# A change to a kernel

A Trainium2 kernel in raw Bass. Each change is traced through the code before it is run; then its result is given, and at the end why.

## The inputs

From the reference program:

~~~python
kernel_name = 'mk_adaln_ffn_d2_seqx_r8_b864f3'
~~~

The reference program's inputs, by name, type and shape:

~~~text
x: float32 [32, 128, 128]
cond_1024: float32 [32, 128]
L0_cond_W_z: float32 [128, 128]
L0_cond_U_z: float32 [128, 128]
L0_cond_C_z: float32 [128, 128]
L0_cond_b_z: float32 [128]
L0_cond_W_r: float32 [128, 128]
L0_cond_U_r: float32 [128, 128]
L0_cond_C_r: float32 [128, 128]
L0_cond_b_r: float32 [128]
L0_cond_W: float32 [128, 128]
L0_cond_U: float32 [128, 128]
L0_cond_C: float32 [128, 128]
L0_cond_b: float32 [128]
L0_ffn_rW: float32 [128, 8]
L0_ffn_rb: float32 [8]
L0_ffn_W1: float32 [8, 128, 512]
L0_ffn_b1: float32 [8, 512]
L0_ffn_W2: float32 [8, 512, 128]
L0_ffn_b2: float32 [8, 128]
L0_ffn_sW1: float32 [2, 128, 512]
L0_ffn_sb1: float32 [2, 512]
L0_ffn_sW2: float32 [2, 512, 128]
L0_ffn_sb2: float32 [2, 128]
L1_cond_Wq1: float32 [128, 128]
L1_cond_bq1: float32 [128]
L1_cond_Wq2: float32 [128, 128]
L1_cond_bq2: float32 [128]
L1_cond_Wk1: float32 [128, 128]
L1_cond_bk1: float32 [128]
L1_cond_Wk2: float32 [128, 128]
L1_cond_bk2: float32 [128]
L1_cond_Wv: float32 [256, 128]
L1_cond_bv: float32 [128]
L1_cond_alpha: float32 []
L1_ffn_wg: float32 [128, 8]
L1_ffn_fc1_w: float32 [8, 512, 128]
L1_ffn_fc1_b: float32 [8, 512]
L1_ffn_fc2_w: float32 [8, 512, 128]
L1_ffn_fc2_b: float32 [8, 128]
L1_ffn_ln_gamma: float32 [128]
L1_ffn_ln_beta: float32 [128]
~~~

## The kernel

This version passes the check below. Parts that the changes do not touch are left out, as marked.

~~~python
from contextlib import ExitStack
import numpy as np
import concourse.bass as bass
from concourse import mybir
F32 = mybir.dt.float32
F32R = mybir.dt.float32r
U32 = mybir.dt.uint32
ALU = mybir.AluOpType
ACT = mybir.ActivationFunctionType
AX = mybir.AxisListType
P = 128
B, T = 32, 128
# ... lines 13 to 19 left out
STEPS = 8
CH = STEPS * B
# ... lines 22 to 27 left out
ROWW = P + 1
# ... lines 29 to 63 left out
def planned_halves():
    at = {}
    first = min(c for kind, i, c in JOBS) + 2
    for c in range(NCH - 1):
        for q, u in enumerate(shared_units(c)):
            at[2 * STEPS * (c + 1) + SHARED_HALF + (2 * q if c + 1 < first else q)] = u
    for j, (kind, i, c) in enumerate(JOBS):
        if c <= NCH - 3:
            k = j - min(v for v in range(NJ) if JOBS[v][2] == c)
            for hb in range(HB):
                at[2 * STEPS * (c + 2) + TILE_HALF + HB * k + hb] = ("m", j, hb)
    return at
HALVES = planned_halves()
AFTER = [HALVES[x] for x in sorted(HALVES) if x >= 2 * STEPS * NCH]
# ... lines 78 to 82 left out
class Slots:
    def __init__(self):
# ... lines 85 to 87 left out
        for c in range(NCH):
            for hf in range(2 * STEPS):
                self.scan[s] = (c * STEPS + hf // 2, hf % 2)
                self.chunk_half[s] = (c, hf)
                if 2 * STEPS * c + hf in HALVES:
                    self.place(s, HALVES[2 * STEPS * c + hf])
# ... lines 94 to 137 left out
    def slot_of(self, c, hf):
        return next(s for s, x in self.chunk_half.items() if x == (c, hf))
    def is_last(self, u):
        kind, a, q = self.units[u]
        return q == NSH * HB - 1 if kind == "s" else q % HB == HB - 1
    def is_first(self, u):
        kind, a, q = self.units[u]
        return q == 0 if kind == "s" else q % HB == 0
PLAN = Slots()
NU0 = len(PLAN.units)
def hi_on_act(u):
    return PLAN.first_slot[u] >= PLAN.slot_of(NCH, 0)
HIDDEN_DONE = [sum(2 if hi_on_act(v) else 1 for v in range(u + 1)) for u in range(NU0)]
def w1_turns():
    out = []
    for s in range(PLAN.n):
        if s in PLAN.cols:
            out.append(("t", PLAN.cols[s]))
        if s in PLAN.first:
            out.append(("u", PLAN.first[s]))
    return out
W1_TURNS = w1_turns()
W1_TURN = {x: v for v, x in enumerate(W1_TURNS)}
def events(s):
    return PLAN.chunk_half.get(s, (None, None))
def sessions():
    out = [("x", 0), ("cond", 0)]
    for s in range(PLAN.n):
        c, hf = events(s)
        if c is not None:
            if c == 0 and hf == 2:
                out.append(("vec", 0))
            if c >= 1 and hf == times(c)["gates"]:
                out.append(("gates", c - 1))
            if c >= 1 and hf == times(c)["rows"]:
                out.append(("rows", c - 1))
            if c >= 1 and hf == times(c)["count"]:
                out.append(("rank", c - 1))
            if c < NCH - 1 and hf == 9:
                out.append(("x", c + 1))
    return out
SESSIONS = sessions()
BEFORE = {x: SESSIONS[i - 1] for i, x in enumerate(SESSIONS) if i}
PIECES = [(e, k) for e in range(NE0) for k in range(2)]
# ... lines 182 to 188 stand in the diff
RANK_STEPS, PICK_STEPS, NUMBER_STEPS, LAST_STEPS = 4, 6, 5, 6
def build(nc, d, out):
    with ExitStack() as ctx:
        def sb(name, shape, dt=F32):
            return ctx.enter_context(nc.sbuf_tensor(name, shape, dt))
        def sem(name):
            return ctx.enter_context(nc.semaphore(name))
        bank = [ctx.enter_context(nc.psum_tensor(f"bank{i}", [P, 512], F32)) for i in range(8)]
        moe_rows = nc.dram_tensor("moe_rows", (MOE_ROWS, RW), F32, kind="Internal").ap()
        moe_out = nc.dram_tensor("moe_out", (TOPK * N, P), F32, kind="Internal").ap()
        slots = nc.dram_tensor("slot_rows", (SLOT_ROWS, ROWW), F32, kind="Internal").ap()
        results = nc.dram_tensor("result_rows", (TOPK * N, P), F32, kind="Internal").ap()
        ident = sb("ident", [P, P])
        identr = sb("identr", [P, P], F32R)
        vecs = sb("vecs", [P, P])
        vecT = sb("vecT", [P, NVEC])
        iota8 = sb("iota8", [P, E])
        condT = sb("condT", [P, B])
        xT = sb("xT", [P, N])
        x1T = sb("x1T", [P, N])
        wide = sb("wide", [P, B * ROWW])
        w_all = sb("w_all", [P, NE0 * SW], F32R)
        w_hi, w_lo = w_all[:, 0:NE0 * 2 * H], w_all[:, NE0 * 2 * H:2 * NE0 * 2 * H]
        raw = [sb(f"raw{i}", [P, 2 * H]) for i in range(2)]
        alphaT = sb("alphaT", [P, B])
        firsts = sb("firsts", [P, E])
        starts_u = sb("starts_u", [1, E], U32)
        gates_all = sb("gates_all", [P, B * TOPK])
        g_f = [sb(f"g_f{i}", [P, 512]) for i in range(2)]
        g_all = sb("g_all", [P, 10 * H], F32R)
        g_hi = [g_all[:, i * H:(i + 1) * H] for i in (0, 1, 2, 6)]
        g_lo = [g_all[:, i * H:(i + 1) * H] for i in (3, 4, 5, 7)]
        beta_b = sb("beta_b", [P, P])
        alph = sb("alph", [B, 1]); s1 = sb("s1", [B, 4]); a1 = sb("a1", [B, P]); e1 = sb("e1", [B, P])
        a1_pe = sem("a1_pe"); a1_dve = sem("a1_dve"); a1_act = sem("a1_act")
        wv1 = sb("wv1", [P, P]); bvc = sb("bvc", [P, 1]); wg = sb("wg", [P, E]); att_in = sem("att_in")
        hs = [sb(f"hs{i}", [P, GRP * ROWW]) for i in range(2)]
        posi = sb("posi", [P, B * TOPK], U32)
        hid_ready = sem("hid_ready"); pos_ready = sem("pos_ready"); sent_rows = sem("sent_rows")
        wts_in = [sem("wts_in0"), sem("wts_in1")]
        hid_rows = wide[:].rearrange("p (b c) -> p b c", c=ROWW)
        def dispatch(gp, last_slot, g):
            gp.wait_ge(hid_ready, g + 1)
            gp.wait_ge(pos_ready, g + 1)
# ... lines 233 to 245 left out
def mm3(pe, out, a_hi, a_lo, b_hi, b_lo, start, stop):
    pe.matmul(out, a_hi, b_hi, start=start, stop=False, skip_group_check=True)
    pe.matmul(out, a_hi, b_lo, start=False, stop=False, skip_group_check=True)
    return pe.matmul(out, a_lo, b_hi, start=False, stop=stop, skip_group_check=True)
def phase_scan(nc, d, m):
    bank, ident, identr, vecs, vecT = m["bank"], m["ident"], m["identr"], m["vecs"], m["vecT"]
    condT, xT, x1T, wide, w_all, raw, hs = (m[k] for k in ("condT", "xT", "x1T", "wide", "w_all", "raw", "hs"))
# ... lines 253 to 256 left out
    with ExitStack() as ctx:
        def sb(name, shape, dt=F32):
            return ctx.enter_context(nc.sbuf_tensor(name, shape, dt))
# ... lines 260 to 266 left out
        uh = sb("uh", [P, 3 * P])
# ... lines 268 to 278 left out
        kept = sb("kept", [P, B])
        hh = sb("hh", [P, B])
        zhh = sb("zhh", [P, B])
        sbias = sb("sbias", [P, 1])
        rw = sb("rw", [P, E])
        rbb = sb("rbb", [P, E])
        lg = sb("lg", [P, CT * E])
        mx = sb("mx", [P, CT * 8])
        ix = sb("ix", [P, CT * 8], U32)
        ixf = sb("ixf0", [P, CT * 2])
        dlt = sb("dlt", [P, CT])
        th = sb("th", [P, CT])
        mask = sb("mask0", [P, CT * 2 * E])
        mask_b = sb("mask_b", [P, CT * E], BF16)
        lowtri_b = sb("lowtri0_b", [P, P], BF16)
        ones_b = sb("ones0_b", [P, P], BF16)
        run = sb("run0", [P, E])
        loc = sb("loc0", [P, CT * E])
        sel = sb("sel0", [P, CT * 2 * E])
        rank = sb("rank0", [P, CT * 2])
        posf = sb("posf", [P, CT * 2])
        pos_all = sb("pos_all", [P, NCH * CT * 2], U32)
        p128 = sb("p128", [P, 1])
        quarter = [sb(f"quarter{i}", [P, 1]) for i in range(4)]
        number_kq = sb("number_kq", [P, CT * TOPK])
        number = sb("number", [P, CT * TOPK])
        rem = sb("rem", [P, E])
        pick_tab = sb("pick_tab", [P, 3 * E])
        picked = sb("picked", [P, 3 * E])
        most = sb("most", [P, 1])
        pick_er = sb("pick_er", [P, 2])
        tile_er = sb("tile_er", [P, 2 * ND], U32)
        spare_rows = sb("spare_rows", [P, E])
        steps_k = sb("steps_k", [P, N // CH])
        whole = raw[1][:, 780:780 + E * N // CH]
        whole_n = sb("whole_n", [P, E])
        skip_s = sb("skip_s", [P, E])
        skip_d = sb("skip_d", [P, ND - SURE])
        slot_i = sb("slot_i", [P, CT])
        beyond = sb("beyond", [P, CT])
        last_rows = sb("last_rows", [P, E])
        last_rows_u = sb("last_rows_u", [P, E], U32)
        tag_to = sb("tag_to", [P, NJ * CT], U32)
        tag_share = sb("tag_share", [P, NJ * CT])
        dw = [sb(f"dw{i}", [P, SW], F32R)[:] for i in range(DW - 1)] + [m["g_all"][:, 6 * H:10 * H]]
        db = [sb(f"db{i}", [P, HB + 1]) for i in range(DW)]
# ... lines 325 to 330 stand in the diff
        hrow = [raw[i][:, 0:CT * TOPK * RW].rearrange("p (k q c) -> p k q c", q=TOPK, c=RW) for i in range(2)]
        lowtri, condr, vb = raw[0][:, 544:544 + P], raw[0][0:B + 3, 672:672 + P], raw[0][:, 800:800 + 3 * B]
        zrows = raw[1][:, 520:520 + CT * RW]
        xr = [wide[:, i * CT * RW:(i + 1) * CT * RW].rearrange("p (k c) -> p k c", c=RW) for i in range(XR)]
        at = XR * CT * RW
        yT = [wide[:, at + i * CH:at + (i + 1) * CH] for i in range(2)]
        at += 2 * CH
        yrow = [wide[:, at + i * CH:at + (i + 1) * CH] for i in range(YR)]
        at += YR * CH
        yg = [[a[:, 0:GRP * P] for a in hs]] + [[wide[:, at + (2 * i + q) * GRP * P:at + (2 * i + q + 1) * GRP * P] for q in range(TOPK)] for i in range(YG - 1)]
        zt = hs[1][:, 0:2 * ROWW]
        scan_in = sem("scan_in"); small_in = sem("small_in"); x_in = sem("x_in"); w_in = [sem(f"w_in{e}") for e in range(NE0)]
        a1_in = sem("a1_in")
        zeroed = sem("zeroed")
        ident_ready = sem("ident_ready"); setup_pe = sem("setup_pe"); setup_dve = sem("setup_dve")
        vec_pe = sem("vec_pe"); vec_step = sem("vec_step")
        w_hi_act = sem("w_hi_act"); w_lo_dve = sem("w_lo_dve")
        zt_ready = sem("zt_ready"); zrows_ready = sem("zrows_ready"); filled = sem("filled"); const_ready = sem("const_ready")
        xt_acc = sem("xt_acc"); x_kept = sem("x_kept"); x_split = sem("x_split"); prefilled = sem("prefilled")
        r_acc = sem("r_acc"); r_tanh = sem("r_tanh"); z_acc = sem("z_acc"); z_tanh = sem("z_tanh"); rh_ready = sem("rh_ready")
        kept_ready = sem("kept_ready"); hh_acc = sem("hh_acc"); hh_tanh = sem("hh_tanh"); zhh_ready = sem("zhh_ready")
        h_ready = sem("h_ready"); h_split = sem("h_split")
        h1_done = sem("h1_done0"); hidden_done = sem("hidden_done"); hi_ready = sem("hi_ready"); lo_done = sem("lo_done0")
        l2_done = sem("l2_done"); y_read = sem("y_read")
        cols_acc = sem("cols_acc"); cols_ready = sem("cols_ready"); yT_ready = sem("yT_ready0"); back_acc = sem("back_acc"); yrow_ready = sem("yrow_ready")
        rows_in = [sem(f"moe_rows_in{i}") for i in range(XR)]; dw_in = [sem(f"dw_in{i}") for i in range(DW)]; db_in = [sem(f"db_in{i}") for i in range(DW)]
        y_sent = [sem(f"y_sent{i}") for i in range(YR)]; tags_ready = sem("tags_ready")
        yg_in = [sem(f"yg_in{i}") for i in range(YG)]; added = sem("added"); mix_acc = sem("mix_acc"); mixed = sem("mixed")
        gate_acc = sem("gate_acc"); gate_step = sem("gate_step"); gate_tanh = sem("gate_tanh"); lg_ready = sem("lg_ready")
        hrow_acc = sem("hrow_acc"); hrow_ready = sem("hrow_ready"); rank_acc = sem("rank_acc0"); rank_step = sem("rank_step"); rank_seen = sem("rank_seen")
        place_ready = sem("place_ready"); number_step = sem("number_step"); pick_step = sem("pick_step"); rem_ready = sem("rem_ready")
        last_step = sem("last_step"); clamped = sem("clamped"); skip_ready = sem("skip_ready"); beyond_ready = sem("beyond_ready")
        sent_h = [sem(f"sent_h{i}") for i in range(2)]
        bias5_ready = sem("bias5_ready"); run_zero = sem("run_zero0")
        small_bank = bank[7]
        xt_cols = small_bank[:, CH:2 * CH]
        xT_bt = xT[:].rearrange("p (t b) -> p b t", b=B)
        y_src = moe_out.rearrange("(q g b p) c -> q g p b c", q=TOPK, b=GRP, p=P)
        def half(a, k):
            return a[:, k * CH:(k + 1) * CH]
        def w1_bank(turn):
            return half(bank[2 + turn % 3], 0)
        def y_bank(n, k):
            return half(bank[5 + n % 2], k)
        def gf(u):
            return half(g_f[u % 2], u // 2 % 2)
        def ghi(u):
            return half(g_hi[u % 3], u // 3 % 2)
        def glo(u):
            return half(g_lo[u % 3], u // 3 % 2)
# ... lines 381 to 412 left out
        def small_bank_free(eng, what, c):
# ... lines 414 to 418 left out
            elif kind == "cond":
                eng.wait_ge(setup_dve, 2)
            elif kind == "vec":
                eng.wait_ge(x_kept, 1)
            elif kind == "gates":
                eng.wait_ge(lg_ready, b + 1)
            elif kind == "rows":
# ... lines 426 to 428 left out
        with nc.Block() as block:
            @block.sync
            def _(sp):
                def load_x(n):
                    for k in range(CT):
                        sp.dma_start(xrows[:, k * P:(k + 1) * P],
                                     d["x"][:, n * STEPS + k * STEPS // CT:n * STEPS + (k + 1) * STEPS // CT, :].rearrange("b t c -> t b c")).then_inc(x_in, 16)
# ... lines 436 to 532 left out
            def _(gp):
# ... lines 534 to 549 left out
                gp.iota(number_kq[:], pattern=[[STEPS // CT, CT], [N, TOPK]], base=0, channel_multiplier=0, allow_small_or_imprecise_dtypes=True).then_inc(const_ready, 1)
                gp.wait_ge(setup_dve, 7)
# ... lines 552 to 564 left out
                    gp.indirect_dma_start(out=moe_rows, out_offset=bass.IndirectOffsetOnAxis(ap=pos_all[:, i:i + 1], axis=0),
                                          in_=hrow[c % 2][:, o // TOPK, o % TOPK, :], in_offset=None,
                                          bounds_check=last_row, oob_is_err=False).then_inc(sent_h[c % 2], 16)
                def send(j, k):
                    if k == 0:
                        gp.wait_ge(tags_ready, 2 * (j + 1))
                        gp.wait_ge(yrow_ready, j + 1)
                    i = j * CT + k
                    gp.indirect_dma_start(out=moe_out, out_offset=bass.IndirectOffsetOnAxis(ap=tag_to[:, i:i + 1], axis=0),
                                          in_=yrow[j % YR][:, k * P:(k + 1) * P], in_offset=None,
                                          bounds_check=last_out, oob_is_err=False).then_inc(y_sent[j % YR], 16)
                gp.wait_ge(a1_dve, 5)
                gp.memset(zt, 0.0).then_inc(zt_ready, 1)
                gp.wait_ge(zt_ready, 1)
                gp.memset(zt.rearrange("p (n c) -> p n c", c=ROWW)[:, :, P:ROWW], FAR).then_inc(zt_ready, 1)
                for s in range(PLAN.n):
                    if s - 1 in PLAN.first and not hi_on_act(PLAN.first[s - 1]):
                        high_part(PLAN.first[s - 1])
                    c, hf = events(s)
                    first = 10 if c is not None and c < NCH else 7
                    if c is not None and c >= 1 and first <= hf < first + CT * TOPK:
                        spread(c - 1, hf - first)
                    for k in range(CT):
                        if s - k in PLAN.send:
                            send(PLAN.send[s - k], k)
            @block.tensor
            def _(pe):
                def turn_x(n):
                    pe.wait_ge(x_in, 16 * CT * (n + 1))
                    if n:
                        small_bank_free(pe, "x", n)
                    for k in range(CT):
                        t = pe.transpose(xt_cols[:, k * P:(k + 1) * P], xrows[:, k * P:(k + 1) * P], ident[:])
                    t.then_inc(xt_acc, 1)
                def prefill(n, q):
                    pe.wait_ge(x_split, 2 * n + 2)
                    dst = (half(bank[1], 0), half(bank[0], 0), half(bank[1], 1))[q].rearrange("p (s c) -> p s c", s=STEPS)
                    mm3(pe, dst, wx_hi[:, q * P:(q + 1) * P], wx_lo[:, q * P:(q + 1) * P],
                        x_hi[:].rearrange("p (s b) -> p s b", b=B), x_lo[:].rearrange("p (s b) -> p s b", b=B), q != 2, False)
                    for v in (vb_hi, vb_lo):
                        b_ = v[:, q * B:(q + 1) * B].unsqueeze(1).broadcast_to([P, STEPS, B])
                        t = pe.matmul(dst, identr[:], b_, start=False, stop=False, skip_group_check=True)
                    t.then_inc(prefilled, 1)
                def scan_half(n, hf):
# ... lines 609 to 618 stand in the diff
                    else:
                        pe.wait_ge(rh_ready, n + 1)
                        pe.wait_ge(z_tanh, n + 1)
                        pe.matmul(half(bank[1], 1)[:, ts], uh[:, 2 * P:3 * P], rh[:], start=False, stop=False, skip_group_check=True).then_inc(hh_acc, 1)
                def next_chunk(c, hf):
                    if hf == 2 * STEPS - 1 and c + 1 < NCH:
                        pe.wait_ge(hh_tanh, STEPS * (c + 1))
                        prefill(c + 1, 0)
                        return 5
                    if hf == 0:
                        pe.wait_ge(z_tanh, STEPS * c + 1)
                        prefill(c, 2)
                        return 5
                    return 5 if hf == 2 * STEPS - 2 and c + 1 < NCH else 0
                def keep_clock(turn, n):
                    if n > 0:
                        w1_free(turn)
                    for k in range(n):
                        pe.matmul(half(bank[2 + turn % 3], 1), identr[:], identr[:].unsqueeze(1).broadcast_to([P, CT, P]), start=True, stop=True, skip_group_check=True)
                def w1_free(turn):
                    if turn >= 3:
                        kind, i = W1_TURNS[turn - 3]
                        if kind == "u":
                            pe.wait_ge(hidden_done, HIDDEN_DONE[i])
                        else:
                            pe.wait_ge(cols_ready, 2 * i + 2)
                def turn_rows(j):
                    turn = W1_TURN[("t", j)]
                    pe.wait_ge(rows_in[j % XR], 16 * (j // XR + 1))
                    w1_free(turn)
                    for k in range(CT):
                        t = pe.transpose(w1_bank(turn)[:, k * P:(k + 1) * P], xr[j % XR][:, k, 0:P], ident[:])
                    t.then_inc(cols_acc, 1)
                def first_layer(u):
                    kind, a, q = PLAN.units[u]
                    turn = W1_TURN[("u", u)]
                    if kind == "m":
                        x_h, x_l = xs_hi[a % 2], xs_lo[a % 2]
                        if q == 0:
                            pe.wait_ge(cols_ready, 2 * a + 2)
                            if is_dynamic(u):
                                t = DYN_JOBS.index(a)
                                pe.wait_ge(dw_in[t % DW], 16 * (t // DW + 1))
                    else:
# ... lines 663 to 690 left out
                def gates(c):
                    pe.wait_ge(h_ready, STEPS * (c + 1) + 1)
                    small_bank_free(pe, "gates", c)
                    for k in range(CT):
                        t = pe.matmul(small_bank[:, k * E:(k + 1) * E], h[c][:, k * P:(k + 1) * P], rw[:], start=(k == 0), stop=(k == CT - 1), skip_group_check=True)
# ... lines 696 to 701 left out
                def count(c):
# ... lines 703 to 705 left out
                    pe.matmul(small_bank[:, 0:CT * E], lowtri_b[:], mask_b[:], start=True, stop=False, skip_group_check=True)
                    pe.matmul(small_bank[:, E:2 * E], ones_b[:], mask_b[:, 0:E], start=False, stop=False, skip_group_check=True)
                    for k in range(CT):
                        t = pe.matmul(total, ones_b[:], mask_b[:, k * E:(k + 1) * E], start=False, stop=(k == CT - 1), skip_group_check=True)
                    t.then_inc(rank_acc, 1)
                def mix(g):
# ... lines 712 to 714 left out
                    for k in range(GRP):
                        t = pe.transpose(bank[2 + g % 2][:, k * P:(k + 1) * P], yg[g % YG][0][:, k * P:(k + 1) * P], ident[:])
# ... lines 717 to 722 left out
                pe.wait_ge(setup_dve, 2)
                for g in range(3):
                    t = pe.matmul(bank[4][:, g * B:(g + 1) * B], cv[:, g * P:(g + 1) * P], condT[:], start=(g == 0), stop=(g == 2), skip_group_check=True)
                t.then_inc(setup_pe, 1)
                pe.wait_ge(setup_dve, SETUP_DVE)
# ... lines 728 to 730 left out
                for s in range(PLAN.n):
# ... lines 732 to 749 left out
                    if c is not None:
# ... lines 751 to 754 left out
                        if c == 0 and hf == 6:
                            pe.wait_ge(a1_in, 80)
                            pe.matmul(bank[5][0:B, 0:P], condT[:], wq1, start=True, stop=True, skip_group_check=True)
                            pe.matmul(bank[5][0:B, P:2 * P], condT[:], wk1, start=False, stop=True, skip_group_check=True).then_inc(a1_pe, 1)
# ... lines 759 to 771 left out
            def _(act):
                for dst, src in (
                    (cv[:, 0:P], d["L0_cond_C_z"]), (cv[:, P:2 * P], d["L0_cond_C_r"]), (cv[:, 2 * P:3 * P], d["L0_cond_C"]),
                    (uh[:, 0:P], d["L0_cond_U_z"]), (uh[:, P:2 * P], d["L0_cond_U_r"]), (uh[:, 2 * P:3 * P], d["L0_cond_U"]),
# ... lines 776 to 794 left out
                def scan_half(n, hf):
                    t = n % STEPS
                    ts = slice(t * B, (t + 1) * B)
                    if hf == 0:
                        act.wait_ge(r_acc, n + 1)
                        act.activation(tr[:], half(bank[0], 0)[:, ts], ACT.Tanh, scale=0.5).then_inc(r_tanh, 1)
                        act.wait_ge(z_acc, n + 1)
                        act.activation(tz[:], half(bank[1], 0)[:, ts], ACT.Tanh, scale=0.5).then_inc(z_tanh, 1)
                    else:
                        act.wait_ge(hh_acc, n + 1)
                        act.activation(hh[:], half(bank[1], 1)[:, ts], ACT.Tanh).then_inc(hh_tanh, 1)
# ... lines 806 to 848 left out
                        tile_sum(PLAN.sum_ends[s])
                    if c is not None:
                        if c == 0 and hf == 4:
                            keep_x(0)
                        if c < NCH - 1 and hf == 12:
                            keep_x(c + 1)
                        if c >= 1 and hf == times(c)["tanh"]:
                            act.wait_ge(gate_step, GATE_STEPS * (c - 1) + GATE_DELTA)
                            act.activation(th[:], dlt[:], ACT.Tanh, scale=0.5).then_inc(gate_tanh, 1)
                        if c >= 1 and hf == times(c)["rows_out"]:
                            rows_of_h(c - 1)
            @block.vector
            def _(dve):
                def split_x(n, part):
                    if part == 0:
                        dve.wait_ge(xt_acc, n + 1)
                        atleast(dve, prefilled, 3 * n)
                        dve.tensor_copy(x_hi[:], xt_cols).then_inc(x_split, 1)
                    else:
                        dve.wait_ge(x_split, 2 * n + 1)
                        dve.tensor_tensor(x_lo[:], xt_cols, x_hi[:], ALU.subtract).then_inc(x_split, 1)
                def vectors():
                    dve.wait_ge(vec_pe, 1)
                    dve.tensor_copy(vecT[:], small_bank[:, 0:NVEC]).then_inc(vec_step, 1)
                    dve.wait_ge(vec_step, 1)
                    dve.tensor_tensor(sbias[:], vecT[:, R_SB2:R_SB2 + 1], vecT[:, R_SB2 + 1:R_SB2 + 2], ALU.add).then_inc(vec_step, 1)
                    dve.wait_ge(vec_step, 2)
                    dve.tensor_scalar(sbias[:], sbias[:], 0.5, None, ALU.mult).then_inc(vec_step, 1)
                    b5 = bias5[:].rearrange("p (e k) -> p e k", k=HB + 1)
                    dve.tensor_copy(b5[:, :, 0:HB], vecT[:, R_B1:R_B1 + HB * E].rearrange("p (e k) -> p e k", k=HB)).then_inc(bias5_ready, 1)
                    dve.tensor_copy(b5[:, :, HB:HB + 1], vecT[:, R_B2:R_B2 + E].unsqueeze(2)).then_inc(bias5_ready, 1)
                def a1_scores():
                    dve.wait_ge(a1_pe, 1)
                    dve.tensor_tensor(q1, bank[5][0:B, 0:P], bq1, ALU.add).then_inc(a1_dve, 1)
                    dve.tensor_tensor(k1, bank[5][0:B, P:2 * P], bk1, ALU.add).then_inc(a1_dve, 1)
                    dve.wait_ge(a1_dve, 2)
                    dve.tensor_tensor_reduce(out=e1[:], in0=q1, in1=k1, scale=1.0, scalar=0.0, op0=ALU.mult, op1=ALU.add,
                                             accum_out=s1[:, 0:1]).then_inc(a1_dve, 1)
                    dve.wait_ge(a1_dve, 3)
                    dve.tensor_scalar(a1[:], s1[:, 0:1].broadcast_to([B, P]), SCALE, None, ALU.mult).then_inc(a1_dve, 1)
                    dve.wait_ge(a1_dve, 4)
                    dve.tensor_reduce(s1[:, 1:2], a1[:], AX.X, ALU.max, negate=True).then_inc(a1_dve, 1)
                def scan_half(n, hf):
                    c, t = n // STEPS, n % STEPS
# ... lines 893 to 898 stand in the diff
                    else:
                        dve.wait_ge(hh_tanh, n + 1)
                        dve.scalar_tensor_tensor(out=zhh[:], in0=tz[:], scalar=1.0, in1=hh[:], op0=ALU.add, op1=ALU.mult).then_inc(zhh_ready, 1)
                        dve.wait_ge(zhh_ready, n + 1)
                        dve.wait_ge(kept_ready, n + 1)
                        dve.scalar_tensor_tensor(out=h[c][:, t * B:(t + 1) * B], in0=kept[:], scalar=-0.5, in1=zhh[:], op0=ALU.mult, op1=ALU.add).then_inc(h_ready, 1)
                def split_weights(i):
                    e, k = PIECES[i]
                    dve.wait_ge(w_hi_act, i + 1)
                    dve.tensor_tensor(w_part(e, 2 * k + 1), loaded(e)[:, k * H:(k + 1) * H], w_part(e, 2 * k), ALU.subtract).then_inc(w_lo_dve, 1)
                def split_h(c, part):
                    hi, lo = columns_of(c)
                    if part == 0:
                        dve.wait_ge(h_ready, STEPS * (c + 1) + 1)
                        if c >= 2:
                            dve.wait_ge(h1_done, last_unit("s", c - 2) + 1)
                        dve.tensor_copy(hi[:], h[c][:]).then_inc(h_split, 1)
                    else:
                        dve.wait_ge(h_split, 2 * c + 1)
                        dve.tensor_tensor(lo[:], h[c][:], hi[:], ALU.subtract).then_inc(h_split, 1)
                def columns(j):
                    src = w1_bank(W1_TURN[("t", j)])
                    dve.wait_ge(cols_acc, j + 1)
                    if j >= 2:
                        dve.wait_ge(h1_done, PLAN.job_units[j - 2][-1] + 1)
                    dve.tensor_copy(xs_hi[j % 2][:], src).then_inc(cols_ready, 1)
                    dve.wait_ge(cols_ready, 2 * j + 1)
                    dve.tensor_tensor(xs_lo[j % 2][:], src, xs_hi[j % 2][:], ALU.subtract).then_inc(cols_ready, 1)
                def tags(j):
                    to, at = tag_to[:, j * CT:(j + 1) * CT].unsqueeze(2), xr[j % XR][:, :, P:P + 1]
                    kind, i, c = JOBS[j]
                    if kind == "d" and i < SURE:
                        dve.tensor_scalar(to, at, 1.0, None, ALU.mult).then_inc(tags_ready, 1)
                    else:
                        if kind == "s":
                            dve.wait_ge(last_step, LAST_STEPS)
                            skip = skip_s[:, i:i + 1]
                        else:
                            dve.wait_ge(skip_ready, i - SURE + 1)
                            skip = skip_d[:, i - SURE:i - SURE + 1]
                        if j > NJ_SURE:
                            dve.wait_ge(tags_ready, 2 * j)
                        dve.tensor_scalar(beyond[:], slot_i[:], skip, -FAR, ALU.is_ge, ALU.mult).then_inc(beyond_ready, 1)
                        dve.wait_ge(beyond_ready, j - NJ_SURE + 1)
                        dve.scalar_tensor_tensor(out=to, in0=at, scalar=FAR, in1=beyond[:].unsqueeze(2), op0=ALU.add, op1=ALU.add).then_inc(tags_ready, 1)
# ... lines 944 to 987 left out
                def gate_b(c):
# ... lines 989 to 995 left out
                    dve.tensor_scalar(hrow[c % 2][:, :, :, P:P + 1], number[:].rearrange("p (k q c) -> p k q c", q=TOPK, c=1), float(STEPS * c), None, ALU.add).then_inc(gate_step, 1)
# ... lines 997 to 1045 left out
                        if t >= SURE:
                            dve.tensor_scalar(skip_d[:, t - SURE:t - SURE + 1], most[:], -1000.0, 1000.0 * CH, ALU.mult, ALU.add).then_inc(skip_ready, 1)
                        dve.wait_ge(pick_step, n + 2)
                        dve.tensor_reduce(pick_er[:], v3(picked, E)[:, 0:2, :], AX.X, ALU.add).then_inc(pick_step, 1)
                    if part == 2:
                        dve.tensor_tensor(rem[:], rem[:], picked[:, 2 * E:3 * E], ALU.subtract).then_inc(pick_step, 1)
                        dve.tensor_tensor(pick_tab[:, E:2 * E], pick_tab[:, E:2 * E], picked[:, 2 * E:3 * E], ALU.add).then_inc(pick_step, 1)
                        dve.wait_ge(pick_step, n + 3)
                        dve.tensor_scalar(tile_er[:, 2 * t:2 * t + 2], pick_er[:], 1.0, None, ALU.mult).then_inc(pick_step, 1)
                def last_tiles():
                    dve.wait_ge(rank_seen, NCH)
                    dve.tensor_scalar(spare_rows[:], run[:], float(-CH), 0.0, ALU.add, ALU.max).then_inc(last_step, 1)
                    dve.wait_ge(last_step, 1)
                    dve.scalar_tensor_tensor(out=last_rows[:], in0=iota8[:], scalar=float(N), in1=spare_rows[:], op0=ALU.mult, op1=ALU.add).then_inc(last_step, 1)
                    dve.wait_ge(last_step, 2)
                    dve.tensor_scalar(last_rows_u[:], last_rows[:], 1.0, None, ALU.mult).then_inc(last_step, 1)
                    dve.tensor_tensor(v3(whole, N // CH), run[:].unsqueeze(2).broadcast_to([P, E, N // CH]), steps_k[:].unsqueeze(1).broadcast_to([P, E, N // CH]), ALU.is_ge).then_inc(last_step, 1)
                    dve.wait_ge(last_step, 4)
                    dve.tensor_reduce(whole_n[:], v3(whole, N // CH), AX.X, ALU.add).then_inc(last_step, 1)
                    dve.wait_ge(last_step, 5)
                    dve.scalar_tensor_tensor(out=skip_s[:], in0=whole_n[:], scalar=float(CH), in1=spare_rows[:], op0=ALU.mult, op1=ALU.subtract).then_inc(last_step, 1)
                def add(g):
                    dve.wait_ge(yg_in[g % YG], 16 * TOPK * (g // YG + 1))
                    dve.tensor_tensor(yg[g % YG][0], yg[g % YG][0], yg[g % YG][1], ALU.add).then_inc(added, 1)
                def finish(g):
                    dve.wait_ge(mix_acc, g + 1)
                    dve.wait_ge(y_read, NCH)
                    dve.tensor_tensor(x1T[:, g * GRP * P:(g + 1) * GRP * P].rearrange("p (b t) -> p b t", b=GRP), xT_bt[:, g * GRP:(g + 1) * GRP, :],
                                      bank[2 + g % 2][:].rearrange("p (b t) -> p b t", b=GRP), ALU.add).then_inc(mixed, 1)
                dve.memset(h[-1][:, CH - B:CH], 0.0).then_inc(h_ready, 1)
                split_x(0, 0)
                split_x(0, 1)
                dve.wait_ge(setup_pe, 1)
                dve.tensor_copy(condT[:], small_bank[:, 0:B]).then_inc(setup_dve, 1)
                dve.tensor_copy(bcol[:], small_bank[:, B:B + 3]).then_inc(setup_dve, 1)
                dve.tensor_scalar(uh[:, 0:2 * P], uh[:, 0:2 * P], 0.5, None, ALU.mult).then_inc(setup_dve, 1)
                dve.tensor_scalar(uh[:, 2 * P:3 * P], uh[:, 2 * P:3 * P], 0.25, None, ALU.mult).then_inc(setup_dve, 1)
                dve.tensor_copy(wx_hi[:], wx).then_inc(setup_dve, 1)
                dve.wait_ge(ident_ready, 3)
                dve.tensor_copy(identr[:], ident[:]).then_inc(setup_dve, 1)
                dve.wait_ge(setup_dve, 6)
                dve.tensor_tensor(wx_lo[:], wx, wx_hi[:], ALU.subtract).then_inc(setup_dve, 1)
                dve.wait_ge(setup_pe, 2)
                for g in range(3):
# ... lines 1090 to 1095 stand in the diff
                dve.memset(pick_tab[:, 2 * E:3 * E], float(CH)).then_inc(run_zero, 1)
                dve.tensor_scalar(rem[:], iota8[:], 1.0 / 16.0, None, ALU.mult).then_inc(run_zero, 1)
                dve.tensor_copy(pick_tab[:, 0:E], iota8[:]).then_inc(run_zero, 1)
                dve.tensor_scalar(pick_tab[:, E:2 * E], iota8[:], float(N), None, ALU.mult).then_inc(run_zero, 1)
                dve.wait_ge(const_ready, 2)
                dve.tensor_copy(lowtri_b[:], lowtri[:]).then_inc(run_zero, 1)
                dve.tensor_scalar(ones_b[:], lowtri[:], 0.0, 1.0, ALU.mult, ALU.add).then_inc(run_zero, 1)
                for s in range(PLAN.n):
                    if s in PLAN.scan:
                        scan_half(*PLAN.scan[s])
                    c, hf = events(s)
                    if (c, hf) in PIECE_LOW_AT:
                        split_weights(PIECE_LOW_AT[(c, hf)])
                    if s in PLAN.split:
                        split_h(*PLAN.split[s])
                    if s - 1 in PLAN.cols:
                        columns(PLAN.cols[s - 1])
                        tags(PLAN.cols[s - 1])
                    if s - 3 in PLAN.first:
                        low_part(PLAN.first[s - 3])
                    if s in PLAN.sum_ends:
                        summed(PLAN.sum_ends[s])
                    if s - 1 in PLAN.back:
                        rows_back(PLAN.back[s - 1])
                    if c is not None:
                        if c == 0 and hf == 3:
                            vectors()
                        if c == 0 and hf == 7:
                            a1_scores()
                        if c >= 1 and hf == times(c)["scores"]:
                            gate_scores(c - 1)
                        if c >= 1 and hf == times(c)["second"]:
                            gate_second(c - 1)
                        if c >= 1 and hf == times(c)["masks"]:
                            gate_masks(c - 1)
                        if c >= 1 and hf == times(c)["share"]:
                            gate_b(c - 1)
                        if c >= 1 and hf in times(c)["places"]:
                            places(c - 1, times(c)["places"].index(hf))
                        if c == 0 and hf == 5:
                            numbers()
                        if (c, hf) == (NCH, 7):
                            last_tiles()
                        if c < NCH - 1 and hf in (10, 11):
# ... lines 1140 to 1147 left out
def phase_attention(nc, d, m):
    bank, ident, identr, vecT = m["bank"], m["ident"], m["identr"], m["vecT"]
# ... lines 1150 to 1161 left out
    with ExitStack() as ctx:
        def sb(name, shape, dt=F32):
            return ctx.enter_context(nc.sbuf_tensor(name, shape, dt))
        def sem(name):
            return ctx.enter_context(nc.semaphore(name))
# ... lines 1167 to 1204 left out
        bq, bk, bv0, bv1, bs, bt, bh, bm = bank
# ... lines 1206 to 1218 left out
        with nc.Block() as block:
# ... lines 1220 to 1236 left out
            def _(pe):
# ... lines 1238 to 1245 left out
                def values(g):
# ... lines 1247 to 1250 left out
                    for k in range(2):
                        for i in range(2):
                            j = 2 * k + i
                            dst = bv[k][:, seq(i, VW)]
                            pe.matmul(dst, xg_hi[:, seq(j)], w_hi[:, WV:WV + VW], start=(i == 0), stop=False, skip_group_check=True)
                            pe.matmul(dst, xg_hi[:, seq(j)], w_lo[:, WV:WV + VW], start=False, stop=False, skip_group_check=True)
                            pe.matmul(dst, xg_lo[:, seq(j)], w_hi[:, WV:WV + VW], start=False, stop=False, skip_group_check=True)
                            b = g * GRP + j
                            one = identr[0:B, b:b + 1].broadcast_to([B, P])
                            pe.matmul(dst, one, cvr_hi[:], start=False, stop=False, skip_group_check=True)
                            t = pe.matmul(dst, one, cvr_lo[:], start=False, stop=True, skip_group_check=True)
# ... lines 1262 to 1268 left out
                def keep_clock(g):
                    if g:
                        pe.wait_ge(hid_ready, g)
                    for k in range(6):
                        pe.matmul(bh[:], identr[:], identr[:].unsqueeze(1).broadcast_to([P, GRP, P]), start=True, stop=True, skip_group_check=True)
                def scores(g):
# ... lines 1275 to 1278 left out
                    for j in range(GRP):
                        t = pe.matmul(bs[:, seq(j)], qT[:, seq(j)], kT[:, seq(j)], start=(j == 0), stop=True, skip_group_check=True)
                    t.then_inc(s_acc, 1)
                def attend(g):
# ... lines 1283 to 1287 left out
                    for j in range(GRP):
                        t = pe.matmul(logits[:, seq(j, E)], amT[:, seq(j)], w[:, j * VW + P:(j + 1) * VW], start=(j == 0), stop=True, skip_group_check=True)
# ... lines 1290 to 1292 left out
                    for j in range(GRP):
                        t = pe.matmul(bh[:, seq(j)], amT[:, seq(j)], w[:, j * VW:j * VW + P], start=(j == 0), stop=True, skip_group_check=True)
# ... lines 1295 to 1301 left out
                def count(g):
# ... lines 1303 to 1306 left out
                    pe.matmul(cum, lowtri_b[:], mask, start=True, stop=False, skip_group_check=True)
                    for j in range(GRP - 1):
                        later = cum[:, (j + 1) * TE:ME].rearrange("p (k c) -> p k c", c=TE)
                        pe.matmul(later, ones_b[:], mask[:, seq(j, TE)].unsqueeze(1).broadcast_to([P, GRP - 1 - j, TE]),
                                  start=False, stop=False, skip_group_check=True)
                    for j in range(GRP):
                        t = pe.matmul(total, ones_b[:], mask[:, seq(j, TE)], start=False, stop=(j == GRP - 1), skip_group_check=True)
                    t.then_inc(rank_acc, 1)
                def constants():
# ... lines 1316 to 1322 left out
                    pe.matmul(bh[0:B, P:VW], cvT[:], wg[:], start=False, stop=True, skip_group_check=True).then_inc(set_acc, 1)
# ... lines 1324 to 1535 left out
def phase_experts_norm(nc, d, m, out):
    bank, ident, vecT = m["bank"], m["ident"], m["vecT"]
# ... lines 1538 to 1548 left out
    with ExitStack() as ctx:
        def sb(name, shape, dt=F32):
            return ctx.enter_context(nc.sbuf_tensor(name, shape, dt))
        def sem(name):
            return ctx.enter_context(nc.semaphore(name))
# ... lines 1554 to 1570 left out
        xbank = [bank[0], bank[1]]
        hbank = [bank[2], bank[3], bank[4]]
        ybank = [bank[5], bank[6]]
        rbank = bank[7]
# ... lines 1575 to 1611 left out
        with nc.Block() as block:
# ... lines 1613 to 1666 left out
            def _(pe):
                def columns(e, q, half, k):
                    t0, nt = TILES[k]
                    atleast(pe, rows_in[q] if k else head_in[q], 16 * half)
# ... lines 1671 to 1677 left out
                def fc1(e, q, half):
                    atleast(pe, wts_in[q], 32 * half)
# ... lines 1680 to 1712 left out
                def turn(e, q, pair, more):
                    for u in range(NU):
# ... lines 1715 to 1717 left out
                        elif not before_first(e - 1):
# ... lines 1719 to 1802 left out
            def _(dve):
# ... lines 1804 to 1808 left out
                def destinations(e, q, half):
                    atleast(dve, sent[q], 16 * ST * (half - 1))
                    atleast(dve, touch, NY * (e - 1))
                    atleast(dve, rows_in[q], 16 * half)
                    atleast(dve, head_in[q], 16 * half)
# ... lines 1814 to 1828 left out
                def fc2(e, q, half):
                    atleast(dve, wts_in[q], 32 * half)
# ... lines 1831 to 1839 left out
                def turn(e, q, pair, more):
                    for u in range(NU):
# ... lines 1842 to 1849 left out
                        if more:
                            half = pair + q + 1
                            if u in X_AT:
                                columns(e + 1, 1 - q, X_AT[u])
                            if u == 5:
                                fc2(e + 1, 1 - q, half)
                            if u == FC1_AT - 1:
                                biases(e + 1, 1 - q)
                                destinations(e + 1, 1 - q, half)
# ... lines 1859 to 1937 left out
~~~

## The check

Each version is built for the chip and then run in the instruction-level simulator with its race detector on. The run must end, and the outputs must be finite and agree with the reference within bounds. A version can fail by a data race, a semaphore race, a deadlock, NaN or inf, wrong values, a read of memory that it has not written, or a refusal by the build. The simulator fills memory that was never written with NaN and refuses most reads of bytes that still belong to an earlier tile.

## Change 1, to the kernel above

~~~diff
--- before.py
+++ after.py
@@ -182,7 +182,8 @@
 PIECE_AT = {(0, 3): 0, (0, 5): 1, (0, 8): 2, (0, 12): 3} | {(1 + i // 4, (2, 4, 6, 8)[i % 4]): 4 + i for i in range(16)}
 PIECE_LOW_AT = {(c, hf + 1): i for (c, hf), i in PIECE_AT.items()}
 NSCAN, NSMALL = 13 * 16, 10 * 16
-SETUP_DVE = 12
+SETUP_DVE = 13
+APART = 5 * STEPS
 SETUP_RUN = 5
 A1_DVE = 7
 GATE_DELTA, GATE_MASKS, GATE_STEPS = CT + 1, 4 + 2 * CT, 7 + 2 * CT
@@ -325,6 +326,7 @@
         bias5 = sb("bias5", [P, E * (HB + 1)])
         xs_hi = [sb(f"xs_hi{i}", [P, CH], F32R) for i in range(2)]
         xs_lo = [sb(f"xs_lo{i}", [P, CH], F32R) for i in range(2)]
+        uk = hs[0][:, 2 * P:4 * P]
         wq1, wk1 = hs[0][:, 0:P], hs[0][:, P:2 * P]
         bq1, bk1, q1, k1 = (hs[1][0:B, i * P:(i + 1) * P] for i in range(4))
         cv, wx = raw[1][:, 0:3 * P], raw[1][:, 4 * P:7 * P]
@@ -609,10 +611,18 @@
                     c, t = n // STEPS, n % STEPS
                     ts = slice(t * B, (t + 1) * B)
                     last = h[c][:, (t - 1) * B:t * B] if t else h[c - 1][:, CH - B:CH]
-                    if hf == 0:
+                    if hf == 0 and 1 <= n < APART:
+                        pe.wait_ge(kept_ready, n)
+                        pe.matmul(half(bank[0], 0)[:, ts], uk[:, P:2 * P], kept[:], start=False, stop=False, skip_group_check=True)
+                        pe.matmul(half(bank[1], 0)[:, ts], uk[:, 0:P], kept[:], start=False, stop=False, skip_group_check=True)
+                        pe.wait_ge(zhh_ready, n)
+                        pe.matmul(half(bank[0], 0)[:, ts], uh[:, P:2 * P], zhh[:], start=False, stop=False, skip_group_check=True).then_inc(r_acc, 1)
+                        pe.matmul(half(bank[1], 0)[:, ts], uh[:, 0:P], zhh[:], start=False, stop=False, skip_group_check=True).then_inc(z_acc, 1)
+                    elif hf == 0:
                         pe.wait_ge(h_ready, n + 1)
                         pe.matmul(half(bank[0], 0)[:, ts], uh[:, P:2 * P], last, start=False, stop=False, skip_group_check=True).then_inc(r_acc, 1)
                         pe.matmul(half(bank[1], 0)[:, ts], uh[:, 0:P], last, start=False, stop=False, skip_group_check=True).then_inc(z_acc, 1)
+                    if hf == 0:
                         if t == STEPS - 1 and c + 1 < NCH:
                             pe.wait_ge(r_tanh, n + 1)
                             prefill(c + 1, 1)
@@ -893,6 +903,7 @@
                     last = h[c][:, (t - 1) * B:t * B] if t else h[c - 1][:, CH - B:CH]
                     if hf == 0:
                         dve.wait_ge(r_tanh, n + 1)
+                        dve.wait_ge(h_ready, n + 1)
                         dve.scalar_tensor_tensor(out=rh[:], in0=tr[:], scalar=1.0, in1=last, op0=ALU.add, op1=ALU.mult).then_inc(rh_ready, 1)
                         dve.wait_ge(z_tanh, n + 1)
                         dve.scalar_tensor_tensor(out=kept[:], in0=tz[:], scalar=-1.0, in1=last, op0=ALU.add, op1=ALU.mult).then_inc(kept_ready, 1)
@@ -1090,6 +1101,7 @@
                     dve.tensor_scalar(vb[:, g * B:(g + 1) * B], bank[4][:, g * B:(g + 1) * B], bcol[:, g:g + 1], None, ALU.add).then_inc(setup_dve, 1)
                 dve.wait_ge(setup_dve, 10)
                 dve.tensor_copy(vb_hi[:], vb[:]).then_inc(setup_dve, 1)
+                dve.tensor_scalar(uk, uh[:, 0:2 * P], -0.5, None, ALU.mult).then_inc(setup_dve, 1)
                 dve.wait_ge(setup_dve, 11)
                 dve.tensor_tensor(vb_lo[:], vb[:], vb_hi[:], ALU.subtract).then_inc(setup_dve, 1)
                 dve.memset(run[:], 0.0).then_inc(run_zero, 1)
~~~

### Trace

1. The diff, hunk by hunk.
 - `SETUP_DVE` goes 12 to 13, and `APART = 5 * STEPS` = 40 is new.
 - `uk = hs[0][:, 2 * P:4 * P]` is a new F32 view of SBUF.
 - PE `scan_half`, hf 0: for 1 <= n < 40, the two matmuls on `last` become four. Two use `uk` and `kept` behind `kept_ready` n, and two use `uh` and `zhh` behind `zhh_ready` n. They write bank[0] half 0 and bank[1] half 0. The old pair stays for the other n, and the last-step prefill sits under its own `if hf == 0`.
 - DVE `scan_half`, hf 0: gains `dve.wait_ge(h_ready, n + 1)`.
 - DVE setup: gains a `tensor_scalar` that writes `uk` and increments `setup_dve`.

2. Setup count. The increments are condT 1, bcol 2, uh 3 and 4, wx_hi 5, identr 6, wx_lo 7, three vb pieces 8 to 10, vb_hi 11, uk 12, vb_lo 13. The constant 13 agrees. Can `wait_ge(setup_dve, 11)` be met by `uk` instead of vb_hi? Both are VectorE instructions, a strict FIFO by the Trainium skill's PSUM page. The wait at 10 stands before both, so value 11 is vb_hi's. `uk` reads `uh` from increments 3 and 4, covered by the wait at 10. PE waits `SETUP_DVE` = 13 before its scan loop, so `uk` is written before its first read.

3. Memory of `uk`. `GRP` is 4 (a [P, 512] bank is viewed with b=GRP groups of 128), so hs[0] has 4 * 129 = 516 columns and 256:512 fits. `wq1, wk1` take 0:256. `zt` and the `bq1..k1` views are in hs[1]. `yg[0][0]` is hs[0][:, 0:512], which overlaps, but it gathers rows of `moe_out` for the final mix, while the last `uk` read is at n = 39, in chunk 4 of 16. The line that issues the gather is left out, so its exact wait is not visible. All operands of the new matmuls are F32 in SBUF, [128, 128] stationary and [128, 32] moving, with 32 output columns: legal.

4. Arithmetic. The step ends with h = -0.5 * kept + zhh. Therefore uh.T @ h = (-0.5 uh).T @ kept + uh.T @ zhh, and `uk` holds -0.5 times the already scaled `uh`. Column order is kept: 0:P for z into bank[1], P:2P for r into bank[0]. At n = 1, `kept_ready` 1 and `zhh_ready` 1 are step 0's results. At n = 39, the values 39 belong to step 38. n = 0 has no previous kept and takes the old branch, and n = 40 returns to it with `h_ready` 41. Only rounding differs.

5. Accumulation bits. `prefill(1, 0)` at n = 7, hf 15 opens bank[1] with start=True. The added matmuls have start=False and follow in PE order, so each adds onto the prefilled columns. Moving the `t == STEPS - 1` block leaves its condition and its `r_tanh` wait as before.

6. Does any writer overrun a reader now that PE no longer waits on `h_ready`?
 - `kept` of step n is written after `z_tanh` n+1, which follows `z_acc` n+1 on the last of the four matmuls. MATMULs complete in program order, so PE's reads of kept are over.
 - The h write of step n-1 also reads `kept` and `zhh`. The added DVE wait on `h_ready` n+1 closes that, and also the read of `last` by rh.
 - `tr`: ACT rewrites it after `r_acc` n+1, behind `zhh_ready` n, which is after rh of n-1 on DVE.
 - `tz` and `hh`: both were read by zhh of n-1, and `zhh_ready` n precedes `r_acc` n+1 and what follows it.
 The SBUF hazards close.

7. Now PSUM by bank. `half(bank[1], 0)` and `half(bank[1], 1)` are 256 F32 columns each, 1 KiB apiece, together one 2 KiB bank. The PSUM page of the Trainium skill says that a TensorE write and a ScalarE read of one bank and quadrant at the same time collide even on disjoint columns. Who reads bank[1] while the new matmul may write it?
 Trip n = 1. At step 0, hf 1, PE waits `rh_ready` 1 and `z_tanh` 1, then writes bank[1] half 1 with `.then_inc(hh_acc, 1)`. ACT waits `hh_acc` 1, then runs `act.activation(hh[:], half(bank[1], 1)[:, ts], ACT.Tanh).then_inc(hh_tanh, 1)`, a read of bank[1].
 PE's next scan half is n = 1, hf 0: `pe.wait_ge(kept_ready, n)`. kept of step 0 needs only `z_tanh` 1 and the preceding DVE work; it does not need `hh_tanh`. So PE passes, writes bank[0], then issues `pe.matmul(half(bank[1], 0)[:, ts], uk[:, 0:P], kept[:], ...)`. Nothing in the printed step waits for `hh_tanh` 1 first. `zhh_ready` 1 would imply it, but that wait stands after this matmul.

8. Is there another edge through the work between the two halves? `prefill(c, 2)` waits `z_tanh`, not `hh_tanh`, and runs at hf 0. `prefill(c + 1, 0)` does wait `hh_tanh` 8(c+1), which covers n = 8, 16, 24 and 32, but not n = 1..7 and the like. In a middle trip, n = 20, kept_ready 20 gives no relation to hh_tanh 20 either. `keep_clock`, `first_layer` and `turn_rows` wait on `hidden_done`, `cols_ready` and DMA counts, and some slot lines are left out. Independent PE work can delay the write but is not an order. In the old code `h_ready` n+1 followed zhh, which followed `hh_tanh` n, so that wait also separated the bank accesses.
 The kernel guards precisely this elsewhere: the hh matmul waits `z_tanh` n+1, although it reads only `rh`, because z's tanh reads bank[1]. That guard has lost its mirror image here.

9. Other banks: the kept matmul into bank[0] follows tr's read through `z_tanh` 1 and kept, since ACT reads r before z in its FIFO. That one is ordered. Deadlock: every new wait points to step n-1 results, which need only earlier PE work, so no cycle appears.

10. Weighing. Values, counts, setup order and SBUF reuse hold. The fault is the unordered pair in bank[1]: the `uk`/`kept` z matmul of step n against ACT's hh tanh of step n-1, first at n = 1 and repeated in most steps up to 39. A detector that follows banks should report it as a data race before the outputs are compared. The residual doubt is whether a left-out PE line supplies the edge, or whether the race check is per byte. The forecast is a PSUM bank conflict.

Verdict before the run: it fails with a data race (chance of passing: 10 in 100).

### Result

The version failed with a data race.

~~~text
PsumBankConflict: PSUM bank conflict (core 0): Activation READ(bank1) and the earlier PE WRITE(bank1) both use PSUM bank 1, partitions 0-31, and nothing orders them: the earlier instruction is PE instruction #33 and engine Activation is only synchronized with PE instructions through #24.
Prior Instruction I-2643 :  PE Matmult out=[dt.float32@bank1_set+32:[[512, 128], [1, 32]]] in=[dt.float32@kept_set:[[32, 128], [1, 32]], dt.float32@hs0_set+256:[[516, 128], [1, 128]]] start_tensor_calc=False stop_tensor_calc=False tile_size=(128, 128) tile_position=(0, 0) 
Current Instruction I-7216 : ACT Activation wait:S[hh_acc]>=1 out=[dt.float32@hh_set:[[32, 128], [1, 32]]] in=[dt.float32@bank1_set+256:[[512, 128], [1, 32]], 0, 1, 0] func=ActivationFunctionType.Tanh  update:S[hh_tanh]++1
~~~

## Trying a fix

Step 7 found this fault: PE's write at `bank1_set+32` from `hs0_set+256` is the `uk` matmul of n = 1, and ACT's read at `bank1_set+256` is the tanh incrementing `hh_tanh`. The write needs `hh_tanh` n first; bank[0]'s needs no such wait.

~~~diff
--- before.py
+++ after.py
@@ -615,4 +615,5 @@
                         pe.wait_ge(kept_ready, n)
                         pe.matmul(half(bank[0], 0)[:, ts], uk[:, P:2 * P], kept[:], start=False, stop=False, skip_group_check=True)
+                        pe.wait_ge(hh_tanh, n)
                         pe.matmul(half(bank[1], 0)[:, ts], uk[:, 0:P], kept[:], start=False, stop=False, skip_group_check=True)
                         pe.wait_ge(zhh_ready, n)
~~~

`hh_tanh` n is the completion of step n-1's tanh, so every early write into bank[1] now follows that read. The wait needs only the earlier hh matmul, and `hh_tanh` n+1 comes after this PE work, so neither a deadlock nor a semaphore race appears. Both split matmuls remain. The main doubt is a second fault that the first hid, likely in the left-out users of `hs[0]`, where `uk` lies. Chance of passing: 85 in 100.

The patched version passed the check.

The run confirms that `pe.wait_ge(hh_tanh, n)` orders the pair, with no deadlock or semaphore race; the patched version was not run on a chip. The patch cures the fault and keeps both early matmuls. It gives up the z matmul's overlap with the previous hh tanh; that matmul still stands ahead of `zhh_ready` n. The forecast's doubt about left-out users of `hs[0]` was a guess, and no fault showed there.

## Why change 1 failed

The rule comes from the message and the PSUM page: a TensorE write and a ScalarE read in one bank and quadrant must be ordered, even on disjoint columns. Before the change, `h_ready` n + 1 gave that order through h, zhh and `hh_tanh` n.

The PSUM page reports `PSUM_COLLISION` and wrong data for reads overlapping such writes on trn2, so on a chip the tanh can read wrong values when the two overlap. This kernel was not run there.

The trace in hindsight. Step 7 decided it, and step 8 found no other printed order for the pair at n = 1, which the message bears out.

One detail of step 2 is false: `uk` reads `uh[:, 0:2 * P]`, which increment 3 alone writes; increment 4 scales `uh[:, 2 * P:3 * P]`. The wait at 10 covers both, so its conclusion stands. Recounted: `setup_dve` reaches 13; bank[1] halves are 1 KiB each; `prefill(c + 1, 0)` covers n = 8, 16, 24 and 32, leaving 35 of the 39 new steps that this wait does not cover; the message itself shows the pair of n = 1 alone.

Step 3 took `GRP` as 4 from a bank view; the message's row of 516 supports it. Its `yg` gather wait and step 8's slot lines were left out. The first result settles that no left-out line orders the pair, and that the checker compares banks, since the two column ranges are disjoint. Step 9's claim on bank[0] fits the patched version, which keeps that early matmul with no added wait.

To carry over. When a matmul is moved ahead by waiting on an earlier product than before, check which reads and writes by ScalarE or VectorE the old wait also ordered, anywhere in its PSUM bank on the quadrants that it writes, disjoint columns included.
